# Full raw kernel for a segment-parallel GRU feeding a capacity-limited top-2 mixture of experts, hand-synchronised across five engines

A Trainium2 kernel in raw Bass, reviewed for correctness before it was run.

## The reference

~~~python
import numpy as np
import jax
import jax.numpy as jnp
def _softmax(x, axis=-1):
    return jax.nn.softmax(x, axis=axis)
def _gelu(x):
    return jax.nn.gelu(x, approximate=True)
def _silu(x):
    return jax.nn.silu(x)
def _sigmoid(x):
    return jax.nn.sigmoid(x)
def _layernorm(x, axis=-1, eps=1e-05):
    m = jnp.mean(x, axis=axis, keepdims=True)
    v = jnp.var(x, axis=axis, keepdims=True)
    return (x - m) / jnp.sqrt(v + eps)
def _scatter_add(tgt, idx, src, axis=0):
    return tgt.at[idx].add(src)
def _segment_sum(src, seg, n):
    return jax.ops.segment_sum(src, seg, n)
kernel_name = 'mk_adaln_ffn_d1_seqx_r4_d3d012'
def setup_inputs(seed: int=0):
    np.random.seed(seed)
    _w = jnp.asarray
    def _rec_inputs():
        import jax
        import jax.numpy as jnp
        _rk = jax.random.key(seed)
        x = -1.394e-06 + 0.9999 * jax.random.normal(jax.random.fold_in(_rk, 1), (4, 512, 512), jnp.float32)
        _lenS = 512 - jax.random.randint(jax.random.fold_in(_rk, 7), (4,), 0, max(1, 512 // 4) + 1, jnp.int32)
        _lenS2 = 512 - jax.random.randint(jax.random.fold_in(_rk, 8), (4,), 0, max(1, 512 // 4) + 1, jnp.int32)
        cond_2048 = -0.00499425 + 1.0058 * jax.random.normal(jax.random.fold_in(_rk, 11), (4, 512), jnp.float32)
        return (x, cond_2048)
    x, cond_2048 = _rec_inputs()
    def _L0_cond_setup():
        import jax, jax.numpy as jnp
        import numpy as np
        B, T, D = (16, 128, 512)
        key = jax.random.key(seed)
        k0, k1, k2, k3 = jax.random.split(key, 4)
        scale = 1.0 / np.sqrt(D)
        return {'initial_state': jax.random.normal(k0, (B, D), jnp.float32), 'inputs': jax.random.normal(k1, (B, T, D), jnp.float32), 'W_ih': jax.random.normal(k2, (D, 3 * D), jnp.float32) * scale, 'W_hh': jax.random.normal(k3, (D, 3 * D), jnp.float32) * scale, 'b_ih': jnp.zeros((3 * D,), jnp.float32), 'b_hh': jnp.zeros((3 * D,), jnp.float32)}
    _L0_cond_all = _L0_cond_setup()
    _L0_cond_in = {k: v for k, v in _L0_cond_all.items() if k in ('W_ih', 'W_hh', 'b_ih', 'b_hh')}
    del _L0_cond_all
    def _L0_ffn_setup():
        import jax, jax.numpy as jnp
        import numpy as np
        B, T, D, E, H = (4, 512, 512, 4, 2048)
        TOPK = 2
        CAPACITY_FACTOR = 1
        key = jax.random.key(seed)
        k0, k1, k2, k3 = jax.random.split(key, 4)
        x = jax.random.normal(k0, (B, T, D), dtype=jnp.float32)
        Wg = jax.random.normal(k1, (D, E), dtype=jnp.float32) * 0.02
        bg = jnp.zeros((E,), dtype=jnp.float32)
        W1 = jax.random.normal(k2, (E, D, H), dtype=jnp.float32) * (1.0 / np.sqrt(D))
        W2 = jax.random.normal(k3, (E, H, D), dtype=jnp.float32) * (1.0 / np.sqrt(H))
        return {'x': x, 'Wg': Wg, 'bg': bg, 'W1': W1, 'W2': W2}
    _L0_ffn_all = _L0_ffn_setup()
    _L0_ffn_in = {k: v for k, v in _L0_ffn_all.items() if k in ('Wg', 'bg', 'W1', 'W2')}
    del _L0_ffn_all
    return {'x': x, 'cond_2048': cond_2048, 'L0_cond_W_ih': _L0_cond_in['W_ih'], 'L0_cond_W_hh': _L0_cond_in['W_hh'], 'L0_cond_b_ih': _L0_cond_in['b_ih'], 'L0_cond_b_hh': _L0_cond_in['b_hh'], 'L0_ffn_Wg': _L0_ffn_in['Wg'], 'L0_ffn_bg': _L0_ffn_in['bg'], 'L0_ffn_W1': _L0_ffn_in['W1'], 'L0_ffn_W2': _L0_ffn_in['W2']}
def reference(x, cond_2048, L0_cond_W_ih, L0_cond_W_hh, L0_cond_b_ih, L0_cond_b_hh, L0_ffn_Wg, L0_ffn_bg, L0_ffn_W1, L0_ffn_W2):
    import jax
    import jax.numpy as jnp
    def _L0_cond_ref(initial_state, inputs, W_ih, W_hh, b_ih, b_hh):
        import jax, jax.numpy as jnp
        import numpy as np
        B, T, D = (16, 128, 512)
        def cell(h, x):
            gi = x @ W_ih + b_ih
            gh = h @ W_hh + b_hh
            i_r, i_z, i_n = jnp.split(gi, 3, axis=-1)
            h_r, h_z, h_n = jnp.split(gh, 3, axis=-1)
            r = jax.nn.sigmoid(i_r + h_r)
            z = jax.nn.sigmoid(i_z + h_z)
            n = jnp.tanh(i_n + r * h_n)
            h_new = (1.0 - z) * n + z * h
            return (h_new, h_new)
        xs = jnp.swapaxes(inputs, 0, 1)
        _, hs = jax.lax.scan(cell, initial_state, xs)
        return jnp.swapaxes(hs, 0, 1)
    def _L0_ffn_ref(x, Wg, bg, W1, W2):
        import jax, jax.numpy as jnp
        import numpy as np
        B, T, D, E, H = (4, 512, 512, 4, 2048)
        TOPK = 2
        CAPACITY_FACTOR = 1
        Bq, Tq, Dq = x.shape
        N = Bq * Tq
        capacity = int(N * CAPACITY_FACTOR / E)
        flat_x = x.reshape(N, Dq)
        logits = flat_x @ Wg + bg
        top_vals, top_idx = jax.lax.top_k(logits, TOPK)
        sparse = jnp.full_like(logits, -jnp.inf)
        sparse = sparse.at[jnp.arange(N)[:, None], top_idx].set(top_vals)
        probs = jax.nn.softmax(sparse, axis=-1)
        out = jnp.zeros_like(flat_x)
        for i in range(E):
            assigned = (top_idx == i).any(axis=-1)
            score = jnp.where(assigned, probs[:, i], -jnp.inf)
            sel_p, sel_idx = jax.lax.top_k(score, capacity)
            p = jnp.where(jnp.isfinite(sel_p), sel_p, 0.0)[:, None]
            tok = flat_x[sel_idx]
            h = jax.nn.gelu(tok @ W1[i], approximate=False)
            y = h @ W2[i] * p
            out = out.at[sel_idx].add(y)
        return out.reshape(Bq, Tq, Dq)
    x = x + _L0_ffn_ref(_L0_cond_ref(cond_2048, x, L0_cond_W_ih, L0_cond_W_hh, L0_cond_b_ih, L0_cond_b_hh), L0_ffn_Wg, L0_ffn_bg, L0_ffn_W1, L0_ffn_W2)
    return x
_drawn_inputs = setup_inputs
def setup_inputs(seed=0):
    import zlib
    import numpy as np
    out = dict(_drawn_inputs(seed))
    spreads = {'L0_cond_b_ih': (0.0, 0.1), 'L0_cond_b_hh': (0.0, 0.1), 'L0_ffn_bg': (0.0, 0.1)}
    factors = {'cond_2048': 3.948}
    for name, (base, spread) in spreads.items():
        noise = np.random.default_rng([zlib.crc32(name.encode()), seed]).standard_normal(out[name].shape)
        drawn = base * np.exp(spread * noise) if base else spread * noise
        out[name] = jnp.asarray(drawn.astype(out[name].dtype))
    for name, factor in factors.items():
        out[name] = (out[name] * factor).astype(out[name].dtype)
    return out
~~~

## The kernel

A first version; none has passed the check yet.

The kernel cuts each 512-step GRU sequence into 16 segments and runs all 64 segment columns together. A 20-step burn-in estimates the segment start states, and full sweeps then repeat until the starts agree or 16 rounds have run. The hidden states feed a router with a bitwise threshold search for the top 512 tokens per expert. Each expert gathers its tokens, runs two fp32 matmul layers with Gelu, and scatter-adds weighted rows onto an output preloaded with x.

~~~python
from contextlib import ExitStack
from types import SimpleNamespace
import numpy as np
import concourse.bass as bass
from concourse import mybir
ALU = mybir.AluOpType
ACT = mybir.ActivationFunctionType
AX = mybir.AxisListType
F32 = mybir.dt.float32
F16 = mybir.dt.float16
BF16 = mybir.dt.bfloat16
I32 = mybir.dt.int32
P = 128
SEG = 16
BURN = 20
TOL2 = float(2.0 ** -40)
SEARCH_BITS = 3
SEARCH_PASSES = 10
def gru_moe(nc, x, x_t, cond_t, w_ih, w_hh, b_ih, b_hh, wg, bg, w1, w2, hs_rows, out):
    NB, T, D = x.shape
    N = NB * T
    E, _, H = w1.shape
    CAP = N // E
    L = T // SEG
    COLS = NB * SEG
    KD = D // P
    KH = H // P
    NT = N // P
    NG = CAP // P
    ROW = D + E
    GCOLS = 512
    NC_ = N // GCOLS
    STEPS_C = GCOLS // COLS
    NCAND = 2 ** SEARCH_BITS
    assert COLS == 64 and KD == 4 and BURN % 2 == 0 and BURN <= L and NG == 4 and E == 4
    with ExitStack() as ctx:
        def sb(name, shape, dt=F32):
            return ctx.enter_context(nc.sbuf_tensor(name, shape, dt))
        def sem(name):
            return ctx.enter_context(nc.semaphore(name))
        ps = ctx.enter_context(nc.psum_tensor("ps", [P, 8, 512], F32))
        big = sb("big", [P, 3 * KD * N])
        wa = sb("wa", [P, KD * H])
        wb = sb("wb", [P, KD * 3 * D])
        hx = sb("hx", [P, KD * N])
        gi = big[:, :].rearrange("p (j g c) -> p j g c", j=KD, g=3)
        w2_sb = big[:, 0:KH * D].rearrange("p (k d) -> p k d", k=KH)
        hid = big[:, KH * D:KH * D + KH * CAP].rearrange("p (k c) -> p k c", k=KH)
        rows0 = KH * (D + CAP)
        rows = big[:, rows0:rows0 + 8 * ROW].rearrange("p (n d) -> p n d", n=8)
        later = [rows0 + 8 * ROW]
        def take(n):
            later[0] += n
            return big[:, later[0] - n:later[0]]
        tokrow = take(NG * ROW).rearrange("p (g d) -> p g d", g=NG)
        y = take(2 * D).rearrange("p (i d) -> p i d", i=2)
        later[0] -= 2 * D
        cmp4 = take(NT * E * E).rearrange("p (n e f) -> p n e f", n=NT, e=E)
        cmp5 = take(NT * E * E).rearrange("p (n e f) -> p n e f", n=NT, e=E)
        above = take(E * NCAND * NT).rearrange("p (e c n) -> p e c n", e=E, c=NCAND)
        wih_sb = wa[:, 0:KD * 3 * D].rearrange("p (k m) -> p k m", k=KD)
        w1_sb = wa[:, :].rearrange("p (k h) -> p k h", k=KD)
        whh_sb = wb[:, :].rearrange("p (k m) -> p k m", k=KD)
        slots = wb[:, 0:NT * CAP // 2].bitcast(F16).rearrange("p (n c) -> p n c", n=NT)
        tokT = wb[:, NT * CAP // 2:NT * CAP // 2 + KD * CAP].rearrange("p (k c) -> p k c", k=KD)
        xT = hx[:, :].rearrange("p (n k c) -> p n k c", n=NC_, k=KD)
        hsT = hx[:, :].rearrange("p (k c) -> p k c", k=KD)
        hsT_l = hx[:, :].rearrange("p (k c l) -> p k c l", k=KD, l=L)
        assert later[0] <= 3 * KD * N
        ident = sb("ident", [P, P])
        ones = sb("ones", [P, P])
        onesb = sb("onesb", [P, P], BF16)
        before = sb("before", [P, P], BF16)
        bih = sb("bih", [P, 12])
        bhh = sb("bhh", [P, 12])
        bsum = sb("bsum", [P, 12])
        h0 = sb("h0", [P, KD, NB])
        wg_sb = sb("wg_sb", [P, KD, E])
        bg_sb = sb("bg_sb", [P, E])
        state = sb("state", [P, 2, KD * COLS])
        start = sb("start", [P, KD * COLS])
        pre = sb("pre", [P, KD, 2, COLS])
        rz = sb("rz", [P, KD, 2, COLS])
        rn = sb("rn", [P, KD, COLS])
        cand_in = sb("cand_in", [P, KD, COLS])
        cand = sb("cand", [P, KD, COLS])
        zh = sb("zh", [P, KD, COLS])
        ocand = sb("ocand", [P, KD, COLS])
        dsq = sb("dsq", [P, KD * NB, SEG])
        hsq = sb("hsq", [P, KD * COLS])
        worst = sb("worst", [P, 4])
        flag = sb("flag", [P, SEG + 2], I32)
        lg = sb("lg", [P, NT, E])
        earlier = sb("earlier", [P, E, E])
        rank = sb("rank", [P, NT, E])
        lmax = sb("lmax", [P, NT])
        wsum = sb("wsum", [P, NT])
        prob = sb("prob", [P, NT, E])
        score = sb("score", [P, E, NT])
        steps_i = sb("steps_i", [P, SEARCH_PASSES, NCAND], I32)
        trial = sb("trial", [P, E, NCAND], I32)
        nabove = sb("nabove", [P, E, NCAND])
        keep = sb("keep", [P, E, NCAND])
        thr = sb("thr", [P, E])
        gt = sb("gt", [P, E, NT], BF16)
        eqp = sb("eqp", [P, E, 2 * NT], BF16)
        selp = sb("selp", [P, E, 2 * NT], BF16)
        fits = sb("fits", [P, E, NT], BF16)
        pos = sb("pos", [P, E, NT])
        slot_no = sb("slot_no", [P, CAP], F16)
        tok_id = sb("tok_id", [P, NT], F16)
        idx = sb("idx", [P, NG], I32)
        idx_out = sb("idx_out", [P, NG], I32)
        p_out = sb("p_out", [P, NG])
        state3 = [state[:, i, :].rearrange("p (k c) -> p k c", k=KD) for i in range(2)]
        state_s = state[:, 0, :].rearrange("p (kb s) -> p kb s", s=SEG)
        start_s = start[:, :].rearrange("p (kb s) -> p kb s", s=SEG)
        gate_ps = ps[:, 0:4, 0:3 * COLS].rearrange("p j (g c) -> p j g c", g=3)
        names = """small_loaded whh_loaded x_loaded out_init consts_pool consts_dve bias_ready
             gi_mm gi_ready h_ready gates_mm pre_ready sig_done rn_done
            candin_ready tanh_done ocand_done copied start_saved check_a worst_ready worst_mm flag_written flag_ready
            pe_read act_read pool_read gru_over logits_mm route turned rows_ready rows_free rows_stored exp_in exp_done
            prob_ready nabove_ready total_mm masks_ready eq_mm sel_ready pos_mm pos_ready slots_ready list_mm idx_ready
            gathered tok_turned tokT_ready ffn1_mm hid_ready ffn2_mm y_ready scattered latched w1_loaded w2_loaded
            tables""".split()
        s = {n: sem(n) for n in names}
        S = SimpleNamespace(**s, wih_loaded=[sem(f"wih_loaded_{g}") for g in range(3)])
        block = ctx.enter_context(nc.Block())
        whh_src = w_hh.rearrange("(k p) m -> p k m", p=P)
        wih_src = w_ih.rearrange("(k p) m -> p k m", p=P)
        w1_src = w1.rearrange("e (k p) h -> e p k h", p=P)
        w2_src = w2.rearrange("e (k p) d -> e p k d", p=P)
        rows_dst = hs_rows.rearrange("(n p) d -> n p d", p=P)
        @block.sync
        def _(sp):
            sp.dma_start(xT[:, 0, :, :], x_t[:, 0, :, :]).then_inc(S.x_loaded, 16)
            for g in range(3):
                sp.dma_start(wih_sb[:, :, g * D:(g + 1) * D], wih_src[:, :, g * D:(g + 1) * D]
                             ).then_inc(S.wih_loaded[g], 16)
            sp.wait_ge(S.x_loaded, 16)
            with sp.Fori(1, NC_) as c:
                sp.dma_start(xT[:, bass.ds(c, 1), :, :], x_t[:, bass.ds(c, 1), :, :]).then_inc(S.x_loaded, 16)
                sp.wait_ge(S.x_loaded, 16 * c + 16)
            for k in range(KD):
                sp.dma_start(whh_sb[:, k, :], whh_src[:, k, :]).then_inc(S.whh_loaded, 16)
            sp.dma_start(out.rearrange("b t d -> (b t) d"), x.rearrange("b t d -> (b t) d")).then_inc(S.out_init, 16)
            sp.wait_ge(S.gi_mm, 12 * NC_)
            for k in range(KD):
                sp.dma_start(w1_sb[:, k, :], w1_src[0, :, k, :]).then_inc(S.w1_loaded, 16)
            sp.wait_ge(S.gru_over, 1)
            for k in range(4):
                sp.dma_start(w2_sb[:, 4 * k:4 * k + 4, :], w2_src[0, :, 4 * k:4 * k + 4, :]).then_inc(S.w2_loaded, 16)
            for n in range(NT):
                sp.wait_ge(S.rows_ready, n + 1)
                if n == 0:
                    sp.wait_ge(S.prob_ready, 1)
                sp.dma_start(rows_dst[n], rows[:, n % 8, :]).then_inc(S.rows_stored, 16)
            with sp.Fori(1, E) as e:
                sp.wait_ge(S.ffn1_mm, KH * e)
                for k in range(KD):
                    sp.dma_start(w1_sb[:, k, :],
                                 w1_src[bass.ds(e, 1), :, k, :].rearrange("o p h -> (o p) h")).then_inc(S.w1_loaded, 16)
                sp.wait_ge(S.ffn2_mm, NG * e)
                for k in range(4):
                    sp.dma_start(w2_sb[:, 4 * k:4 * k + 4, :],
                                 w2_src[bass.ds(e, 1), :, 4 * k:4 * k + 4, :].rearrange("o p k d -> (o p) k d")
                                 ).then_inc(S.w2_loaded, 16)
            sp.wait_ge(S.out_init, 16)
            sp.wait_ge(S.rows_stored, 16 * NT)
            sp.wait_ge(S.scattered, 16 * NG * E)
        @block.tensor
        def _(pe):
            pe.wait_ge(S.consts_pool, 1)
            with pe.Fori(0, NC_) as c:
                pe.wait_ge(S.x_loaded, c * 16 + 16)
                for m in range(12):
                    if m >= 2:
                        pe.wait_ge(S.gi_ready, c * 12 + m - 1)
                    if m % 4 == 0:
                        pe.wait_ge(S.wih_loaded[m // 4], 16)
                    for k in range(KD):
                        mm = pe.matmul(ps[:, 2 + m % 2, :], wih_sb[:, k, m * P:(m + 1) * P],
                                       xT[:, bass.ds(c, 1), k, :].rearrange("p o c -> p (o c)"), start=(k == 0), stop=(k == KD - 1))
                    mm.then_inc(S.gi_mm, 1)
                pe.wait_ge(S.gi_ready, c * 12 + 12)
            def gates(src, base):
                have = [0]
                def part(j, ks):
                    for k in ks:
                        if k >= have[0]:
                            pe.wait_ge(S.h_ready, base + k + 1)
                            have[0] = k + 1
                        for g in range(3):
                            mm = pe.matmul(gate_ps[:, j, g, :], whh_sb[:, k, (4 * g + j) * P:(4 * g + j + 1) * P],
                                           state3[src][:, k, :], start=(k == 0 and g == 0), stop=(k == KD - 1),
                                           skip_group_check=True)
                    if ks[-1] == KD - 1:
                        mm.then_inc(S.gates_mm, 1)
                part(0, [0, 1])
                part(1, [0, 1])
                part(0, [2])
                part(1, [2])
                part(0, [3])
                part(1, [3])
                part(2, [0, 1, 2, 3])
                part(3, [0, 1, 2, 3])
            pe.wait_ge(S.whh_loaded, 16 * KD)
            with pe.Fori(0, BURN // 2) as i:
                for u in range(2):
                    gates(u, 8 * i + 4 * u)
            with pe.Fori(0, SEG) as r:
                pe.wait_ge(S.flag_ready, r + 1)
                pe.sem_inc(S.pe_read, 1)
                go = pe.value_load(flag[0:1, bass.ds(r, 1)])
                with pe.If(go > 0):
                    with pe.Fori(0, L // 2) as i:
                        for u in range(2):
                            gates(u, r * (4 * L + 4) + 8 * i + (4 * BURN + 4 + 4 * u))
                    pe.wait_ge(S.worst_ready, r + 1)
                    pe.matmul(ps[0:1, 4, 0:1], worst[:, 2:3], ones[:, 0:1], start=True, stop=True).then_inc(S.worst_mm, 1)
            pe.wait_ge(S.gru_over, 1)
            pe.wait_ge(S.small_loaded, 16 * 5)
            for n in range(NT):
                for k in range(KD):
                    mm = pe.matmul(ps[:, 5, n * E:(n + 1) * E], hsT[:, k, n * P:(n + 1) * P], wg_sb[:, k, :],
                                   start=(k == 0), stop=(k == KD - 1))
            mm.then_inc(S.logits_mm, 1)
            for n in range(NT):
                if n >= 2:
                    pe.wait_ge(S.rows_ready, n - 1)
                for k in range(KD):
                    mm = pe.transpose(ps[:, n % 2, k * P:(k + 1) * P], hsT[:, k, n * P:(n + 1) * P], ident[:, :])
                mm.then_inc(S.turned, 1)
            with pe.Fori(0, SEARCH_PASSES) as i:
                pe.wait_ge(S.nabove_ready, i + 1)
                pe.matmul(ps[:, 6, 0:E * NCAND], ones[:, :], nabove[:, :, :].rearrange("p e c -> p (e c)"),
                          start=True, stop=True).then_inc(S.total_mm, 1)
            def earlier_count(bank, maskp, more):
                o = ps[:, bank, 0:E * NT].rearrange("p (e n) -> p e n", e=E)
                pe.matmul(o, before[:, :], maskp[:, :, NT:2 * NT], start=True, stop=False)
                for d in range(1, NT):
                    mm = pe.matmul(o, onesb[:, :], maskp[:, :, NT - d:2 * NT - d], start=False,
                                   stop=(d == NT - 1 and not more))
                if more:
                    for n in range(NT):
                        mm = pe.matmul(o, onesb[:, :], gt[:, :, n:n + 1].to_broadcast([P, E, NT]), start=False,
                                       stop=(n == NT - 1))
                return mm
            pe.wait_ge(S.masks_ready, 1)
            earlier_count(7, eqp, True).then_inc(S.eq_mm, 1)
            pe.wait_ge(S.sel_ready, 1)
            earlier_count(7, selp, False).then_inc(S.pos_mm, 1)
            def token_list(e):
                pe.wait_ge(S.slots_ready, NT * e + NT)
                for n in range(NT):
                    for g in range(NG):
                        mm = pe.matmul(ps[:, 6, g:g + 1], slots[:, n, g * P:(g + 1) * P], tok_id[:, n:n + 1],
                                       start=(n == 0 and g == 0), stop=(n == NT - 1), skip_group_check=True)
                mm.then_inc(S.list_mm, 1)
            def turn_tokens(e):
                pe.wait_ge(S.gathered, 16 * NG * e + 16 * NG)
                for g in range(NG):
                    if g >= 2:
                        pe.wait_ge(S.tokT_ready, NG * e + g - 1)
                    for k in range(KD):
                        mm = pe.transpose(ps[:, 4 + g % 2, k * P:(k + 1) * P], tokrow[:, g, k * P:(k + 1) * P],
                                          ident[:, :])
                    mm.then_inc(S.tok_turned, 1)
            def expert(e, last):
                pe.wait_ge(S.tokT_ready, NG * e + NG)
                pe.wait_ge(S.w1_loaded, 16 * KD * e + 16 * KD)
                for m in range(KH):
                    if m >= 2:
                        pe.wait_ge(S.hid_ready, KH * e + m - 1)
                    for k in range(KD):
                        mm = pe.matmul(ps[:, m % 2, :], w1_sb[:, k, m * P:(m + 1) * P], tokT[:, k, :],
                                       start=(k == 0), stop=(k == KD - 1))
                    mm.then_inc(S.ffn1_mm, 1)
                if not last:
                    token_list(e + 1)
                pe.wait_ge(S.hid_ready, KH * e + KH)
                pe.wait_ge(S.w2_loaded, 64 * e + 64)
                for g in range(NG):
                    if g >= 2:
                        pe.wait_ge(S.y_ready, NG * e + g - 1)
                    for k in range(KH):
                        mm = pe.matmul(ps[:, 2 + g % 2, :], hid[:, k, g * P:(g + 1) * P], w2_sb[:, k, :],
                                       start=(k == 0), stop=(k == KH - 1))
                    mm.then_inc(S.ffn2_mm, 1)
                    if g == 1 and not last:
                        turn_tokens(e + 1)
                pe.wait_ge(S.y_ready, NG * e + NG)
            token_list(0)
            turn_tokens(0)
            with pe.Fori(0, E - 1) as e:
                expert(e, False)
            expert(E - 1, True)
        @block.scalar
        def _(act):
            act.dma_start(bih[:, :], b_ih).then_inc(S.small_loaded, 16)
            act.dma_start(bhh[:, :], b_hh).then_inc(S.small_loaded, 16)
            act.dma_start(h0[:, :, :], cond_t).then_inc(S.small_loaded, 16)
            act.dma_start(wg_sb[:, :, :], wg).then_inc(S.small_loaded, 16)
            act.dma_start(bg_sb[:, :], bg.rearrange("(o e) -> o e", o=1).to_broadcast([P, E])).then_inc(S.small_loaded, 16)
            act.wait_ge(S.consts_dve, 1)
            act.activation(cand[:, 0, 0:1], ones[:, 0:1], ACT.Sigmoid).then_inc(S.tables, 1)
            act.wait_ge(S.tables, 1)
            def step(base):
                def sig(j):
                    act.wait_ge(S.pre_ready, base + j + 1)
                    act.activation(rz[:, j, :, :], pre[:, j, :, :], ACT.Sigmoid).then_inc(S.sig_done, 1)
                def tanh(j):
                    act.wait_ge(S.candin_ready, base + j + 1)
                    act.activation(cand[:, j, :], cand_in[:, j, :], ACT.Tanh).then_inc(S.tanh_done, 1)
                for f, j in ((sig, 0), (sig, 1), (tanh, 0), (tanh, 1), (sig, 2), (tanh, 2), (sig, 3), (tanh, 3)):
                    f(j)
            with act.Fori(0, BURN // 2) as i:
                for u in range(2):
                    step(8 * i + 4 * u)
            with act.Fori(0, SEG) as r:
                act.wait_ge(S.flag_ready, r + 1)
                act.sem_inc(S.act_read, 1)
                go = act.value_load(flag[0:1, bass.ds(r, 1)])
                with act.If(go > 0):
                    with act.Fori(0, L // 2) as i:
                        for u in range(2):
                            step(4 * L * r + 8 * i + (4 * BURN + 4 * u))
            for n in range(NT):
                act.wait_ge(S.turned, n + 1)
                if n == 0:
                    act.wait_ge(S.gru_over, 1)
                if n >= 8:
                    act.wait_ge(S.rows_stored, 16 * NT // 2)
                act.copy(rows[:, n % 8, 0:D], ps[:, n % 2, :]).then_inc(S.rows_free, 1)
                if n == 3:
                    act.wait_ge(S.exp_in, 1)
                    act.activation(prob[:, :, :], lg[:, :, :], ACT.Exp).then_inc(S.exp_done, 1)
            def gelu(e):
                for m in range(KH):
                    act.wait_ge(S.ffn1_mm, KH * e + m + 1)
                    act.activation(hid[:, m, :], ps[:, m % 2, :], ACT.Gelu).then_inc(S.hid_ready, 1)
            with act.Fori(0, E) as e:
                gelu(e)
        @block.gpsimd
        def _(pool):
            pool.memset(ident[:, :], 0.0).then_inc(S.pool_read, 1)
            pool.wait_ge(S.pool_read, 1)
            pool.affine_select(out=ident[:, :], in_=ident[:, :], compare_op=ALU.not_equal, fill=1.0, base=0,
                               pattern=[[-1, P]], channel_multiplier=1).then_inc(S.consts_pool, 1)
            pool.memset(before[:, :], 0.0).then_inc(S.pool_read, 1)
            pool.wait_ge(S.pool_read, 2)
            pool.affine_select(out=before[:, :], in_=before[:, :], compare_op=ALU.is_ge, fill=1.0, base=0,
                               pattern=[[-1, P]], channel_multiplier=1).then_inc(S.consts_pool, 1)
            pool.iota(slot_no[:, :], [[1, CAP]], base=0, channel_multiplier=0,
                      allow_small_or_imprecise_dtypes=True).then_inc(S.consts_pool, 1)
            pool.iota(tok_id[:, :], [[P, NT]], base=0, channel_multiplier=1,
                      allow_small_or_imprecise_dtypes=True).then_inc(S.consts_pool, 1)
            pool.memset(earlier[:, :, :], 0.0).then_inc(S.pool_read, 1)
            pool.wait_ge(S.pool_read, 3)
            pool.affine_select(out=earlier[:, :, :], in_=earlier[:, :, :], compare_op=ALU.is_ge, fill=1.0, base=0,
                               pattern=[[-1, E], [1, E]], channel_multiplier=0).then_inc(S.consts_pool, 1)
            pool.memset(worst[:, 3:4], 0.0).then_inc(S.copied, 2)
            with pool.Fori(0, SEG) as r:
                pool.wait_ge(S.flag_ready, r + 1)
                pool.sem_inc(S.pool_read, 1)
                go = pool.value_load(flag[0:1, bass.ds(r, 1)])
                with pool.If(go > 0):
                    with pool.Fori(0, L // 2) as i:
                        for u in range(2):
                            pool.wait_ge(S.h_ready, r * (4 * L + 4) + 8 * i + (4 * BURN + 8 + 4 * u))
                            pool.tensor_copy(
                                hsT_l[:, :, :, bass.ds(2 * i + u, 1)].rearrange("p k c o -> p k (c o)"),
                                state3[1 - u]).then_inc(S.copied, 1)
            def gather(e):
                pool.wait_ge(S.idx_ready, e + 1)
                for g in range(NG):
                    pool.indirect_dma_start(
                        out=tokrow[:, g, :], out_offset=None, in_=hs_rows,
                        in_offset=bass.IndirectOffsetOnAxis(ap=idx[:, g:g + 1], axis=0)).then_inc(S.gathered, 16)
            def scatter(e):
                for g in range(NG):
                    pool.wait_ge(S.y_ready, NG * e + g + 1)
                    pool.indirect_dma_start(
                        out=out.rearrange("b t d -> (b t) d"),
                        out_offset=bass.IndirectOffsetOnAxis(ap=idx_out[:, g:g + 1], axis=0),
                        in_=y[:, g % 2, :], in_offset=None, compute_op=ALU.add).then_inc(S.scattered, 16)
            pool.wait_ge(S.rows_stored, 16 * NT)
            pool.wait_ge(S.out_init, 16)
            gather(0)
            with pool.Fori(0, E - 1) as e:
                pool.wait_ge(S.latched, e + 1)
                gather(e + 1)
                scatter(e)
            scatter(E - 1)
        @block.vector
        def _(dve):
            dve.memset(ones[:, :], 1.0).then_inc(S.consts_dve, 1)
            dve.memset(onesb[:, :], 1.0)
            dve.memset(flag[:, :], 0)
            dve.memset(eqp[:, :, 0:NT], 0.0)
            dve.memset(selp[:, :, 0:NT], 0.0)
            dve.memset(state[:, 0, :], 0.0).then_inc(S.h_ready, 4)
            dve.wait_ge(S.small_loaded, 16 * 5)
            dve.tensor_tensor(bsum[:, 0:8], bih[:, 0:8], bhh[:, 0:8], ALU.add)
            dve.tensor_copy(bsum[:, 8:12], bih[:, 8:12]).then_inc(S.bias_ready, 1)
            dve.wait_ge(S.bias_ready, 1)
            with dve.Fori(0, NC_) as c:
                for m in range(12):
                    dve.wait_ge(S.gi_mm, c * 12 + m + 1)
                    dve.tensor_scalar(gi[:, m % 4, m // 4, bass.ds(c * GCOLS, GCOLS)], ps[:, 2 + m % 2, :],
                                      bsum[:, m:m + 1], None, ALU.add).then_inc(S.gi_ready, 1)
            dve.wait_ge(S.gi_ready, 12 * NC_)
            def step(src, l, base, wait_copy):
                col = l * COLS
                def pre_rz(j):
                    dve.wait_ge(S.gates_mm, base + j + 1)
                    dve.tensor_tensor(pre[:, j, :, :], gate_ps[:, j, 0:2, :], gi[:, j, 0:2, bass.ds(col, COLS)],
                                      ALU.add).then_inc(S.pre_ready, 1)
                def candidate_in(j):
                    dve.wait_ge(S.sig_done, base + j + 1)
                    dve.scalar_tensor_tensor(rn[:, j, :], gate_ps[:, j, 2, :], bhh[:, 8 + j:9 + j], rz[:, j, 0, :],
                                             ALU.add, ALU.mult).then_inc(S.rn_done, 1)
                    dve.tensor_tensor(zh[:, j, :], rz[:, j, 1, :], state3[src][:, j, :], ALU.mult)
                    dve.wait_ge(S.rn_done, base + j + 1)
                    dve.tensor_tensor(cand_in[:, j, :], rn[:, j, :], gi[:, j, 2, bass.ds(col, COLS)],
                                      ALU.add).then_inc(S.candin_ready, 1)
                def blend(j):
                    dve.wait_ge(S.tanh_done, base + j + 1)
                    dve.scalar_tensor_tensor(ocand[:, j, :], rz[:, j, 1, :], -1.0, cand[:, j, :],
                                             ALU.add, ALU.mult).then_inc(S.ocand_done, 1)
                    if j == 0 and wait_copy is not None:
                        dve.wait_ge(S.copied, wait_copy)
                    dve.wait_ge(S.ocand_done, base + j + 1)
                    dve.tensor_tensor(state3[1 - src][:, j, :], zh[:, j, :], ocand[:, j, :],
                                      ALU.subtract).then_inc(S.h_ready, 1)
                pre_rz(0)
                pre_rz(1)
                candidate_in(0)
                candidate_in(1)
                blend(0)
                blend(1)
                pre_rz(2)
                candidate_in(2)
                pre_rz(3)
                blend(2)
                candidate_in(3)
                blend(3)
            def next_start(count):
                dve.tensor_copy(start_s[:, :, 1:SEG], state_s[:, :, 0:SEG - 1]).then_inc(S.start_saved, 1)
                dve.wait_ge(S.start_saved, count)
                dve.tensor_copy(state[:, 0, :], start[:, :]).then_inc(S.h_ready, 4)
            with dve.Fori(0, BURN // 2) as i:
                for u in range(2):
                    step(u, 2 * i + (L - BURN + u), 8 * i + 4 * u, None)
            dve.wait_ge(S.h_ready, 4 * BURN + 4)
            dve.tensor_copy(start_s[:, :, 0:1], h0[:, :, :].rearrange("p k b -> p (k b)").unsqueeze(2))
            next_start(1)
            dve.memset(flag[:, 0:1], 1).then_inc(S.flag_written, 1)
            dve.wait_ge(S.flag_written, 1)
            dve.sem_inc(S.flag_ready, 1)
            with dve.Fori(0, SEG) as r:
                dve.wait_ge(S.flag_ready, r + 1)
                dve.sem_inc(S.consts_dve, 1)
                go = dve.value_load(flag[0:1, bass.ds(r, 1)])
                with dve.If(go > 0):
                    with dve.Fori(0, L // 2) as i:
                        for u in range(2):
                            step(u, 2 * i + u, 4 * L * r + 8 * i + (4 * BURN + 4 * u), L * r + 2 * i + (u + 1))
                    dve.wait_ge(S.h_ready, r * (4 * L + 4) + (4 * BURN + 4 + 4 * L))
                    dve.tensor_tensor(dsq[:, :, 0:SEG - 1], state_s[:, :, 0:SEG - 1], start_s[:, :, 1:SEG],
                                      ALU.subtract).then_inc(S.check_a, 1)
                    dve.tensor_tensor(hsq[:, :], state[:, 0, :], state[:, 0, :], ALU.mult).then_inc(S.check_a, 1)
                    dve.wait_ge(S.check_a, 6 * r + 2)
                    dve.tensor_tensor(dsq[:, :, 0:SEG - 1], dsq[:, :, 0:SEG - 1], dsq[:, :, 0:SEG - 1],
                                      ALU.mult).then_inc(S.check_a, 1)
                    dve.tensor_reduce(worst[:, 1:2], hsq[:, :], AX.X, ALU.max).then_inc(S.check_a, 1)
                    dve.wait_ge(S.check_a, 6 * r + 4)
                    dve.tensor_reduce(worst[:, 0:1], dsq[:, :, 0:SEG - 1], AX.XY, ALU.max).then_inc(S.check_a, 1)
                    dve.wait_ge(S.check_a, 6 * r + 5)
                    dve.scalar_tensor_tensor(worst[:, 2:3], worst[:, 1:2], TOL2, worst[:, 0:1],
                                             ALU.mult, ALU.is_lt).then_inc(S.worst_ready, 1)
                    dve.wait_ge(S.copied, L * r + (L + 2))
                    next_start(r + 2)
                    dve.wait_ge(S.worst_mm, r + 1)
                    dve.tensor_copy(flag[0:1, bass.ds(r + 1, 1)], ps[0:1, 4, 0:1]).then_inc(S.check_a, 1)
                    dve.wait_ge(S.check_a, 6 * r + 6)
                    dve.sem_inc(S.flag_written, 1)
                dve.sem_inc(S.flag_ready, 1)
            dve.sem_inc(S.gru_over, 1)
            dve.wait_ge(S.consts_pool, 5)
            dve.wait_ge(S.logits_mm, 1)
            done = [0]
            def link(ins):
                done[0] += 1
                ins.then_inc(S.route, 1)
                dve.wait_ge(S.route, done[0])
            lgp = ps[:, 5, 0:NT * E].rearrange("p (n e) -> p n e", n=NT)
            mine = lg[:, :, :].unsqueeze(3).to_broadcast([P, NT, E, E])
            other = lg[:, :, :].unsqueeze(2).to_broadcast([P, NT, E, E])
            link(dve.tensor_tensor(lg[:, :, :], lgp, bg_sb[:, :].unsqueeze(1).to_broadcast([P, NT, E]), ALU.add))
            dve.tensor_tensor(cmp4[:, :, :, :], other, mine, ALU.is_gt)
            dve.tensor_tensor(cmp5[:, :, :, :], other, mine, ALU.is_equal)
            link(dve.tensor_reduce(lmax[:, :], lg[:, :, :], AX.X, ALU.max))
            link(dve.tensor_tensor(cmp5[:, :, :, :], cmp5[:, :, :, :],
                                   earlier[:, :, :].unsqueeze(1).to_broadcast([P, NT, E, E]), ALU.mult))
            dve.tensor_tensor(lg[:, :, :], lg[:, :, :], lmax[:, :].unsqueeze(2).to_broadcast([P, NT, E]),
                              ALU.subtract).then_inc(S.exp_in, 1)
            link(dve.tensor_tensor(cmp4[:, :, :, :], cmp4[:, :, :, :], cmp5[:, :, :, :], ALU.add))
            link(dve.tensor_reduce(rank[:, :, :], cmp4[:, :, :, :], AX.X, ALU.add))
            dve.wait_ge(S.exp_done, 1)
            link(dve.scalar_tensor_tensor(prob[:, :, :], rank[:, :, :], 2.0, prob[:, :, :], ALU.is_lt, ALU.mult))
            link(dve.tensor_reduce(wsum[:, :], prob[:, :, :], AX.X, ALU.add))
            link(dve.reciprocal(wsum[:, :], wsum[:, :]))
            link(dve.tensor_tensor(prob[:, :, :], prob[:, :, :], wsum[:, :].unsqueeze(2).to_broadcast([P, NT, E]),
                                   ALU.mult))
            dve.tensor_copy(score[:, :, :], prob[:, :, :].rearrange("p n e -> p e n"))
            link(dve.memset(thr[:, :], 0.0))
            for n in range(NT):
                dve.wait_ge(S.rows_free, n + 1)
                ins = dve.tensor_copy(rows[:, n % 8, D:ROW], prob[:, n, :])
                ins.then_inc(S.rows_ready, 1)
                if n == 0:
                    dve.sem_inc(S.prob_ready, 1)
            for i in range(SEARCH_PASSES):
                shift = SEARCH_BITS * (SEARCH_PASSES - 1 - i)
                for c in range(NCAND):
                    ins = dve.memset(steps_i[:, i, c:c + 1], c << shift)
            link(ins)
            with dve.Fori(0, SEARCH_PASSES) as i:
                base = done[0]
                dve.tensor_tensor(trial[:, :, :], thr[:, :].bitcast(I32).unsqueeze(2).to_broadcast([P, E, NCAND]),
                                  steps_i[:, bass.ds(i, 1), :].to_broadcast([P, E, NCAND]),
                                  ALU.bitwise_or).then_inc(S.route, 1)
                dve.wait_ge(S.route, 4 * i + (base + 1))
                dve.tensor_tensor(above[:, :, :, :], score[:, :, :].unsqueeze(2).to_broadcast([P, E, NCAND, NT]),
                                  trial[:, :, :].bitcast(F32).unsqueeze(3).to_broadcast([P, E, NCAND, NT]),
                                  ALU.is_ge).then_inc(S.route, 1)
                dve.wait_ge(S.route, 4 * i + (base + 2))
                dve.tensor_reduce(nabove[:, :, :], above[:, :, :, :], AX.X, ALU.add).then_inc(S.nabove_ready, 1)
                dve.wait_ge(S.total_mm, i + 1)
                dve.scalar_tensor_tensor(keep[:, :, :], ps[:, 6, 0:E * NCAND].rearrange("p (e c) -> p e c", e=E),
                                         float(CAP), trial[:, :, :].bitcast(F32), ALU.is_ge,
                                         ALU.mult).then_inc(S.route, 1)
                dve.wait_ge(S.route, 4 * i + (base + 3))
                dve.tensor_reduce(thr[:, :], keep[:, :, :], AX.X, ALU.max).then_inc(S.route, 1)
                dve.wait_ge(S.route, 4 * i + (base + 4))
            done[0] += 4 * SEARCH_PASSES
            thr_b = thr[:, :].unsqueeze(2).to_broadcast([P, E, NT])
            ps7 = ps[:, 7, 0:E * NT].rearrange("p (e n) -> p e n", e=E)
            dve.tensor_tensor(gt[:, :, :], score[:, :, :], thr_b, ALU.is_gt)
            link(dve.tensor_tensor(eqp[:, :, NT:2 * NT], score[:, :, :], thr_b, ALU.is_equal))
            dve.sem_inc(S.masks_ready, 1)
            dve.wait_ge(S.eq_mm, 1)
            link(dve.scalar_tensor_tensor(fits[:, :, :], ps7, float(CAP), eqp[:, :, NT:2 * NT], ALU.is_lt, ALU.mult))
            link(dve.tensor_tensor(selp[:, :, NT:2 * NT], fits[:, :, :], gt[:, :, :], ALU.add))
            dve.sem_inc(S.sel_ready, 1)
            dve.wait_ge(S.pos_mm, 1)
            link(dve.scalar_tensor_tensor(pos[:, :, :], ps7, 1.0, selp[:, :, NT:2 * NT], ALU.add, ALU.mult))
            link(dve.tensor_scalar(pos[:, :, :], pos[:, :, :], -1.0, None, ALU.add))
            def one_hot(e):
                for n in range(NT):
                    dve.tensor_scalar(slots[:, n, :], slot_no[:, :], pos[:, bass.ds(e, 1), n:n + 1].rearrange("p o n -> p (o n)"),
                                      None, ALU.is_equal).then_inc(S.slots_ready, 1)
            def make_idx(e):
                dve.wait_ge(S.list_mm, e + 1)
                dve.tensor_copy(idx[:, :], ps[:, 6, 0:NG]).then_inc(S.idx_ready, 1)
            def tokens_T(e):
                for g in range(NG):
                    dve.wait_ge(S.tok_turned, NG * e + g + 1)
                    dve.tensor_copy(tokT[:, :, g * P:(g + 1) * P],
                                    ps[:, 4 + g % 2, :].rearrange("p (k c) -> p k c", k=KD)).then_inc(S.tokT_ready, 1)
            def latch(e):
                dve.tensor_copy(idx_out[:, :], idx[:, :])
                dve.tensor_copy(p_out[:, :], tokrow[:, :, bass.ds(D + e, 1)].rearrange("p g o -> p (g o)")
                                ).then_inc(S.latched, 1)
                dve.wait_ge(S.latched, e + 1)
            def weigh(e, g):
                dve.wait_ge(S.ffn2_mm, NG * e + g + 1)
                if g >= 2:
                    dve.wait_ge(S.scattered, 16 * NG * e + 16 * (g - 1))
                dve.tensor_scalar(y[:, g % 2, :], ps[:, 2 + g % 2, :], p_out[:, g:g + 1], None,
                                  ALU.mult).then_inc(S.y_ready, 1)
            one_hot(0)
            make_idx(0)
            tokens_T(0)
            latch(0)
            with dve.Fori(0, E - 1) as e:
                one_hot(e + 1)
                make_idx(e + 1)
                weigh(e, 0)
                weigh(e, 1)
                tokens_T(e + 1)
                weigh(e, 2)
                weigh(e, 3)
                dve.wait_ge(S.scattered, 16 * NG * e + 16 * NG)
                latch(e + 1)
            for g in range(NG):
                weigh(E - 1, g)
def laid_out(inputs):
    x = np.asarray(inputs['x'])
    nb, t, d = x.shape
    kd, steps = d // P, t // SEG
    x_t = x.reshape(nb * SEG, steps, kd, P).transpose(3, 2, 1, 0).reshape(P, kd, -1, 512).transpose(0, 2, 1, 3)
    return {
        'x': x,
        'x_t': x_t,
        'cond_t': np.asarray(inputs['cond_2048']).reshape(nb, kd, P).transpose(2, 1, 0),
        'w_ih': inputs['L0_cond_W_ih'],
        'w_hh': inputs['L0_cond_W_hh'],
        'b_ih': np.asarray(inputs['L0_cond_b_ih']).reshape(-1, P).T,
        'b_hh': np.asarray(inputs['L0_cond_b_hh']).reshape(-1, P).T,
        'wg': np.asarray(inputs['L0_ffn_Wg']).reshape(kd, P, -1).transpose(1, 0, 2),
        'bg': inputs['L0_ffn_bg'],
        'w1': inputs['L0_ffn_W1'],
        'w2': inputs['L0_ffn_W2'],
    }
def kernel(**inputs):
    import concourse.bacc as bacc
    from concourse.bass_utils import run_bass_kernel_spmd
    nc = bacc.Bacc("TRN2", target_bir_lowering=False, num_devices=1)
    arrays, args = {}, []
    for name, a in laid_out(inputs).items():
        a = np.ascontiguousarray(a)
        arrays[f"in_{name}"] = a
        args.append(nc.dram_tensor(f"in_{name}", a.shape, mybir.dt.from_np(a.dtype), kind="ExternalInput").ap())
    shape = inputs['x'].shape
    experts = inputs['L0_ffn_Wg'].shape[1]
    hs_rows = nc.dram_tensor("hs_rows", (shape[0] * shape[1], shape[2] + experts), F32, kind="Internal").ap()
    out = nc.dram_tensor("out_0", shape, F32, kind="ExternalOutput").ap()
    gru_moe(nc, *args, hs_rows, out)
    r = run_bass_kernel_spmd(nc, [arrays], core_ids=[0])
    return r.results[0]["out_0"]
~~~

## The check

The check is the build for the chip, then a run in the instruction-level simulator with its race detector on. The run must end, and the outputs must be finite and agree with the reference within bounds. The ways it can end:

A. it passes
B. a data race: two accesses to the same memory (SBUF, PSUM or DRAM) that nothing orders, a PSUM bank conflict among them
C. a semaphore race: a wait that different increments can meet, or an increment or clear that is not ordered with a wait and can change what the wait sees
D. deadlock or hang: instructions wait on each other for ever, whether the build finds the cycle, the simulator stops, or the run times out
E. NaN or inf turns up in an output or on the way
F. wrong values: finite, but they differ from the reference by more than the check allows
G. a read of memory that was never written or still holds another tile's data, or an access out of bounds
H. the build refuses the kernel: no space, an operand or instruction that the hardware rules do not allow, or a check of the builder such as low-precision accumulation
I. the chip stops the program with an error

## The review, before the run

**GRU hidden-state count (`h_ready`).** The initial `dve.memset(state[:, 0, :], 0.0)` adds 4, the 20 burn-in steps add 80, and `next_start(1)` adds 4. Round 0 therefore begins at 88. Step t of the round ends at 92 + 4t, and a 32-step round ends at 216. Each later round adds 4L+4 = 132.
- PE is right. Its base is `4 * BURN + 4 + 4 * u` = 84, and it waits for 85 to 88, which is exactly the output of `next_start`.
- Pool is not. It waits for `r * (4 * L + 4) + 8 * i + (4 * BURN + 8 + 4 * u)`, which is 88 at t = 0, and then copies `state3[1 - u]`. That buffer is the destination of step t, complete only at 92 + 4t.
- The other side does not close the gap. `blend(0)` of step t waits for `copied` ≥ L·r + t + 1. Since `copied` starts at 2, that proves only copy t−2. At t = 0 the Pool memset alone satisfies it.
- So Pool's read of `state[1]` and the DVE write of `state[1]` in the same step are unordered. In practice the copy takes the state from two steps earlier.

**End of round on DVE.** `dve.wait_ge(S.h_ready, r * (4 * L + 4) + (4 * BURN + 4 + 4 * L))` waits for 212, while the last four blends raise the count from 212 to 216. `dsq` and `hsq` then read `state[0]` with the last of those writes, `blend(3)`'s, still unproven. The Trainium skill's VectorE page says program order does not make a same-engine read-after-write safe. This is a second unordered pair, also short by 4.

**Routing handshake.** This is a separate fault, later in time.
- PE's transpose n = 2 waits for `S.rows_ready` ≥ 1.
- DVE raises `rows_ready` only after `dve.wait_ge(S.exp_done, 1)`.
- ACT raises `exp_done` only after copying tile 3, which needs `turned` ≥ 4.
- `turned` stops at 2, because PE is held at n = 2.

The bank-reuse wait should follow ACT's copy (`rows_free`). As written, the cycle is closed, and the run would stop here if it got this far.

**Scatter.** `weigh(e, 2)` waits for `scattered` ≥ 64e + 16 with two scatters in flight on one semaphore. The skill's DMA page warns that such a partial count can mix completions. This is weak, but it comes after the faults above.

**Checked and safe:**
- gi phase: banks 2 and 3 alternate under `gi_ready` ≥ 12c + m − 1, and each x chunk load is serialised on `x_loaded`.
- Gate banks: `start` is set only at k = 0, g = 0, so the other gates overwrite cleared bits. The next step writes bank 0 or 1 only after `blend(0)`, and bank 2 or 3 only after `blend(3)`.
- sig/tanh ordering: ACT's order agrees with DVE's order, with four increments per step on each semaphore.
- Flags: columns 0 to 16 of 18 are used and all are zeroed first. `flag_ready` reaches 17, and skipped rounds stay contiguous.
- `rows_stored` ≥ 128: only eight stores can have been issued at that point, so the count means all eight.
- Space: about 184 KiB of large buffers plus about 20 KiB of small ones. The overlay in `big` ends at 23,600 of 24,576 words.
- Layouts: `x_t` columns are step-major, and `hsT_l` restores token order. Token ids up to 2047 are exact in fp16.
- Router: tie masks, threshold bits and slot positions follow the reference's selection. Slot order does not matter for an add.
- Weight reloads wait for `ffn1_mm` and `ffn2_mm` totals, and consumers wait for full load totals.

**Least trusted place:** Pool's `h_ready` wait before the copy into `hsT_l`. It runs in round 0, well before the routing cycle, and has no other ordering behind it. The main alternative is a detector that credits the increments that happened to have arrived, or reports only at the end. The routing stall would then be seen first.

Chances: A 1%, B 70%, C 2%, D 18%, E 1%, F 3%, G 1%, H 4%, I 0%.

Forecast: B

## The result

The version failed with a data race.

~~~text
RaceCondition: Single-core race (core 0)
WRITE(state) without proper synchronization with prior op READ(state) which is Pool instruction #15, but this WRITE is only synchronized with Pool instructions through #14.
Prior Instruction I-1629 :  PL TensorCopy out=[dt.float32@hx_set:R[Pool_tmp_1634][[8192, 128], [32, 256]]] in=[dt.float32@state_set+256:[[512, 128], [1, 256]]]  update:S[copied]++1
Current Instruction I-2181 : DVE TensorTensor wait:S[ocand_done]>=R[DVE_tmp_2127] out=[dt.float32@state_set+256:[[512, 128], [1, 64]]] in=[dt.float32@zh_set:[[256, 128], [1, 64]], dt.float32@ocand_set:[[256, 128], [1, 64]]] op=AluOpType.subtract  update:S[h_ready]++1
~~~

## The repair

A later version passed the same check. Against the failing version:

~~~diff
--- before.py
+++ after.py
@@ -48,13 +48,12 @@
         hid = big[:, KH * D:KH * D + KH * CAP].rearrange("p (k c) -> p k c", k=KH)
         rows0 = KH * (D + CAP)
         rows = big[:, rows0:rows0 + 8 * ROW].rearrange("p (n d) -> p n d", n=8)
+        y = big[:, rows0:rows0 + NG * D].rearrange("p (g d) -> p g d", g=NG)
         later = [rows0 + 8 * ROW]
         def take(n):
             later[0] += n
             return big[:, later[0] - n:later[0]]
         tokrow = take(NG * ROW).rearrange("p (g d) -> p g d", g=NG)
-        y = take(2 * D).rearrange("p (i d) -> p i d", i=2)
-        later[0] -= 2 * D
         cmp4 = take(NT * E * E).rearrange("p (n e f) -> p n e f", n=NT, e=E)
         cmp5 = take(NT * E * E).rearrange("p (n e f) -> p n e f", n=NT, e=E)
         above = take(E * NCAND * NT).rearrange("p (e c n) -> p e c n", e=E, c=NCAND)
@@ -119,10 +118,10 @@
         names = """small_loaded whh_loaded x_loaded out_init consts_pool consts_dve bias_ready
              gi_mm gi_ready h_ready gates_mm pre_ready sig_done rn_done
             candin_ready tanh_done ocand_done copied start_saved check_a worst_ready worst_mm flag_written flag_ready
-            pe_read act_read pool_read gru_over logits_mm route turned rows_ready rows_free rows_stored exp_in exp_done
+            gru_over logits_mm route turned rows_ready rows_copied rows_stored exp_in exp_done
             prob_ready nabove_ready total_mm masks_ready eq_mm sel_ready pos_mm pos_ready slots_ready list_mm idx_ready
             gathered tok_turned tokT_ready ffn1_mm hid_ready ffn2_mm y_ready scattered latched w1_loaded w2_loaded
-            tables""".split()
+            tables sp_waited pool_waited dve_waited pe_waited act_waited pool_consts""".split()
         s = {n: sem(n) for n in names}
         S = SimpleNamespace(**s, wih_loaded=[sem(f"wih_loaded_{g}") for g in range(3)])
         block = ctx.enter_context(nc.Block())
@@ -137,10 +136,9 @@
             for g in range(3):
                 sp.dma_start(wih_sb[:, :, g * D:(g + 1) * D], wih_src[:, :, g * D:(g + 1) * D]
                              ).then_inc(S.wih_loaded[g], 16)
-            sp.wait_ge(S.x_loaded, 16)
-            with sp.Fori(1, NC_) as c:
-                sp.dma_start(xT[:, bass.ds(c, 1), :, :], x_t[:, bass.ds(c, 1), :, :]).then_inc(S.x_loaded, 16)
-                sp.wait_ge(S.x_loaded, 16 * c + 16)
+            for n in range(1, NC_):
+                sp.wait_ge(S.x_loaded, 16 * n)
+                sp.dma_start(xT[:, n, :, :], x_t[:, n, :, :]).then_inc(S.x_loaded, 16)
             for k in range(KD):
                 sp.dma_start(whh_sb[:, k, :], whh_src[:, k, :]).then_inc(S.whh_loaded, 16)
             sp.dma_start(out.rearrange("b t d -> (b t) d"), x.rearrange("b t d -> (b t) d")).then_inc(S.out_init, 16)
@@ -157,10 +155,12 @@
                 sp.dma_start(rows_dst[n], rows[:, n % 8, :]).then_inc(S.rows_stored, 16)
             with sp.Fori(1, E) as e:
                 sp.wait_ge(S.ffn1_mm, KH * e)
+                sp.sem_inc(S.sp_waited, 1)
                 for k in range(KD):
                     sp.dma_start(w1_sb[:, k, :],
                                  w1_src[bass.ds(e, 1), :, k, :].rearrange("o p h -> (o p) h")).then_inc(S.w1_loaded, 16)
                 sp.wait_ge(S.ffn2_mm, NG * e)
+                sp.sem_inc(S.sp_waited, 1)
                 for k in range(4):
                     sp.dma_start(w2_sb[:, 4 * k:4 * k + 4, :],
                                  w2_src[bass.ds(e, 1), :, 4 * k:4 * k + 4, :].rearrange("o p k d -> (o p) k d")
@@ -210,7 +210,7 @@
                     gates(u, 8 * i + 4 * u)
             with pe.Fori(0, SEG) as r:
                 pe.wait_ge(S.flag_ready, r + 1)
-                pe.sem_inc(S.pe_read, 1)
+                pe.sem_inc(S.pe_waited, 1)
                 go = pe.value_load(flag[0:1, bass.ds(r, 1)])
                 with pe.If(go > 0):
                     with pe.Fori(0, L // 2) as i:
@@ -227,7 +227,7 @@
             mm.then_inc(S.logits_mm, 1)
             for n in range(NT):
                 if n >= 2:
-                    pe.wait_ge(S.rows_ready, n - 1)
+                    pe.wait_ge(S.rows_copied, n - 1)
                 for k in range(KD):
                     mm = pe.transpose(ps[:, n % 2, k * P:(k + 1) * P], hsT[:, k, n * P:(n + 1) * P], ident[:, :])
                 mm.then_inc(S.turned, 1)
@@ -319,7 +319,7 @@
                     step(8 * i + 4 * u)
             with act.Fori(0, SEG) as r:
                 act.wait_ge(S.flag_ready, r + 1)
-                act.sem_inc(S.act_read, 1)
+                act.sem_inc(S.act_waited, 1)
                 go = act.value_load(flag[0:1, bass.ds(r, 1)])
                 with act.If(go > 0):
                     with act.Fori(0, L // 2) as i:
@@ -331,7 +331,7 @@
                     act.wait_ge(S.gru_over, 1)
                 if n >= 8:
                     act.wait_ge(S.rows_stored, 16 * NT // 2)
-                act.copy(rows[:, n % 8, 0:D], ps[:, n % 2, :]).then_inc(S.rows_free, 1)
+                act.copy(rows[:, n % 8, 0:D], ps[:, n % 2, :]).then_inc(S.rows_copied, 1)
                 if n == 3:
                     act.wait_ge(S.exp_in, 1)
                     act.activation(prob[:, :, :], lg[:, :, :], ACT.Exp).then_inc(S.exp_done, 1)
@@ -343,36 +343,37 @@
                 gelu(e)
         @block.gpsimd
         def _(pool):
-            pool.memset(ident[:, :], 0.0).then_inc(S.pool_read, 1)
-            pool.wait_ge(S.pool_read, 1)
+            pool.memset(ident[:, :], 0.0).then_inc(S.pool_consts, 1)
+            pool.wait_ge(S.pool_consts, 1)
             pool.affine_select(out=ident[:, :], in_=ident[:, :], compare_op=ALU.not_equal, fill=1.0, base=0,
                                pattern=[[-1, P]], channel_multiplier=1).then_inc(S.consts_pool, 1)
-            pool.memset(before[:, :], 0.0).then_inc(S.pool_read, 1)
-            pool.wait_ge(S.pool_read, 2)
+            pool.memset(before[:, :], 0.0).then_inc(S.pool_consts, 1)
+            pool.wait_ge(S.pool_consts, 2)
             pool.affine_select(out=before[:, :], in_=before[:, :], compare_op=ALU.is_ge, fill=1.0, base=0,
                                pattern=[[-1, P]], channel_multiplier=1).then_inc(S.consts_pool, 1)
             pool.iota(slot_no[:, :], [[1, CAP]], base=0, channel_multiplier=0,
                       allow_small_or_imprecise_dtypes=True).then_inc(S.consts_pool, 1)
             pool.iota(tok_id[:, :], [[P, NT]], base=0, channel_multiplier=1,
                       allow_small_or_imprecise_dtypes=True).then_inc(S.consts_pool, 1)
-            pool.memset(earlier[:, :, :], 0.0).then_inc(S.pool_read, 1)
-            pool.wait_ge(S.pool_read, 3)
+            pool.memset(earlier[:, :, :], 0.0).then_inc(S.pool_consts, 1)
+            pool.wait_ge(S.pool_consts, 3)
             pool.affine_select(out=earlier[:, :, :], in_=earlier[:, :, :], compare_op=ALU.is_ge, fill=1.0, base=0,
                                pattern=[[-1, E], [1, E]], channel_multiplier=0).then_inc(S.consts_pool, 1)
             pool.memset(worst[:, 3:4], 0.0).then_inc(S.copied, 2)
             with pool.Fori(0, SEG) as r:
                 pool.wait_ge(S.flag_ready, r + 1)
-                pool.sem_inc(S.pool_read, 1)
+                pool.sem_inc(S.pool_waited, 1)
                 go = pool.value_load(flag[0:1, bass.ds(r, 1)])
                 with pool.If(go > 0):
                     with pool.Fori(0, L // 2) as i:
                         for u in range(2):
-                            pool.wait_ge(S.h_ready, r * (4 * L + 4) + 8 * i + (4 * BURN + 8 + 4 * u))
+                            pool.wait_ge(S.h_ready, r * (4 * L + 4) + 8 * i + (4 * BURN + 12 + 4 * u))
                             pool.tensor_copy(
                                 hsT_l[:, :, :, bass.ds(2 * i + u, 1)].rearrange("p k c o -> p k (c o)"),
                                 state3[1 - u]).then_inc(S.copied, 1)
             def gather(e):
                 pool.wait_ge(S.idx_ready, e + 1)
+                pool.sem_inc(S.pool_waited, 1)
                 for g in range(NG):
                     pool.indirect_dma_start(
                         out=tokrow[:, g, :], out_offset=None, in_=hs_rows,
@@ -380,15 +381,17 @@
             def scatter(e):
                 for g in range(NG):
                     pool.wait_ge(S.y_ready, NG * e + g + 1)
+                    pool.sem_inc(S.pool_waited, 1)
                     pool.indirect_dma_start(
                         out=out.rearrange("b t d -> (b t) d"),
                         out_offset=bass.IndirectOffsetOnAxis(ap=idx_out[:, g:g + 1], axis=0),
-                        in_=y[:, g % 2, :], in_offset=None, compute_op=ALU.add).then_inc(S.scattered, 16)
+                        in_=y[:, g, :], in_offset=None, compute_op=ALU.add).then_inc(S.scattered, 16)
             pool.wait_ge(S.rows_stored, 16 * NT)
             pool.wait_ge(S.out_init, 16)
             gather(0)
             with pool.Fori(0, E - 1) as e:
                 pool.wait_ge(S.latched, e + 1)
+                pool.sem_inc(S.pool_waited, 1)
                 gather(e + 1)
                 scatter(e)
             scatter(E - 1)
@@ -460,13 +463,13 @@
             dve.sem_inc(S.flag_ready, 1)
             with dve.Fori(0, SEG) as r:
                 dve.wait_ge(S.flag_ready, r + 1)
-                dve.sem_inc(S.consts_dve, 1)
+                dve.sem_inc(S.dve_waited, 1)
                 go = dve.value_load(flag[0:1, bass.ds(r, 1)])
                 with dve.If(go > 0):
                     with dve.Fori(0, L // 2) as i:
                         for u in range(2):
                             step(u, 2 * i + u, 4 * L * r + 8 * i + (4 * BURN + 4 * u), L * r + 2 * i + (u + 1))
-                    dve.wait_ge(S.h_ready, r * (4 * L + 4) + (4 * BURN + 4 + 4 * L))
+                    dve.wait_ge(S.h_ready, r * (4 * L + 4) + (4 * BURN + 8 + 4 * L))
                     dve.tensor_tensor(dsq[:, :, 0:SEG - 1], state_s[:, :, 0:SEG - 1], start_s[:, :, 1:SEG],
                                       ALU.subtract).then_inc(S.check_a, 1)
                     dve.tensor_tensor(hsq[:, :], state[:, 0, :], state[:, 0, :], ALU.mult).then_inc(S.check_a, 1)
@@ -516,7 +519,7 @@
             dve.tensor_copy(score[:, :, :], prob[:, :, :].rearrange("p n e -> p e n"))
             link(dve.memset(thr[:, :], 0.0))
             for n in range(NT):
-                dve.wait_ge(S.rows_free, n + 1)
+                dve.wait_ge(S.rows_copied, n + 1)
                 ins = dve.tensor_copy(rows[:, n % 8, D:ROW], prob[:, n, :])
                 ins.then_inc(S.rows_ready, 1)
                 if n == 0:
@@ -576,9 +579,7 @@
                 dve.wait_ge(S.latched, e + 1)
             def weigh(e, g):
                 dve.wait_ge(S.ffn2_mm, NG * e + g + 1)
-                if g >= 2:
-                    dve.wait_ge(S.scattered, 16 * NG * e + 16 * (g - 1))
-                dve.tensor_scalar(y[:, g % 2, :], ps[:, 2 + g % 2, :], p_out[:, g:g + 1], None,
+                dve.tensor_scalar(y[:, g, :], ps[:, 2 + g % 2, :], p_out[:, g:g + 1], None,
                                   ALU.mult).then_inc(S.y_ready, 1)
             one_hot(0)
             make_idx(0)
~~~

## Which parts matter

Each of these was run through the same check:

- the repair without its part at lines 376 to 392 (from `for g in range(NG):`) of the failing version: gave wrong values ("output 0 (4, 512, 512): relative error 1.396e-01 (under 2e-2 is asked for); farthest at (2, 32, 405): -4.2891435623168945 for 0.3740292191505432")

## Why

**What the tool reports.** The prior READ is a Pool copy from `state_set+256`, 256 columns wide, into `hx`. That is the `u = 0` body of Pool's round loop, `state3[1 - u]` = `state[1]`. The current WRITE is a DVE subtract into the first 64 columns of `state[1]`. That is `blend(0)` with `src` 0, the even step of a pair. Both lie in the sweep rounds, because Pool makes no such copy during burn-in.

**The arithmetic.** The first memset adds 4 to `h_ready`, the 20 burn-in steps add 80 and `next_start(1)` adds 4. Round 0 therefore starts at 88, and step t is complete at 92 + 4t. Pool waits for

`r * (4 * L + 4) + 8 * i + (4 * BURN + 8 + 4 * u)`

which is 88 + 4t for r = 0. That is the count when step t begins. Each full round adds 132, so every round is short by 4.

So copy t may start before step t has written the buffer it copies, and the tool shows the READ coming first. Against Pool's copies, the write is then held only by `wait_copy`, `L * r + 2 * i + (u + 1)`, or t + 1 in round 0. `copied` starts at 2, so this proves copy t−2 and no later copy. That guard is right for the intended scheme, since step t overwrites the state that copy t−2 took. It cannot protect a copy that runs one step early.

Step 0 is the earliest pair that fits. The tool's #14 and #15 are not counted out to a trip here.

**What removes it.** The change of Pool's wait to `4 * BURN + 12 + 4 * u` does. Copy t now follows all four blends of step t, and the unchanged `copied` guard orders the later overwrite after copy t. This is a cure: Pool now also copies the right state. Applying this line alone was not run.

**Other faults the repair mends, not in this message:**
- The end-of-round wait goes from `4 * BURN + 4 + 4 * L` (212) to `4 * BURN + 8 + 4 * L` (216 = 88 + 128). The old number left the last blend, `blend(3)` of the final step, unproven before `dsq` and `hsq` read `state[0]`.
- PE's transposes now wait for `rows_copied` in place of `rows_ready`. In code order, PE at transpose n = 2 waited for `rows_ready` ≥ 1. DVE raises that only after `exp_done`. ACT raises `exp_done` only after tile 3, which needs `turned` ≥ 4. PE had raised `turned` only twice, so the cycle was closed. The failing run stopped before this, so the hang itself is by reading, not run.
- `y` becomes four slots over `rows`, and the partial `scattered` wait goes.

**The partial run.** Without the part at lines 376 to 392, Pool scatters from `y[:, g % 2, :]` while DVE writes `y[:, g, :]`. Tiles 2 and 3 then come from the wrong slots, which explains the relative error of 1.396e-01. The part also holds three added `pool.sem_inc(S.pool_waited, 1)` lines, which no wait reads. The run shows that the DVE side of the `y` change is wrong without the Pool side. It does not show that the old two-slot `y` failed.

**Unrelated to the race.** These are the semaphore renames, the unrolled x load and the added `sem_inc` lines; no line waits on `sp_waited`, `pool_waited`, `dve_waited`, `pe_waited` or `act_waited`. Why they were needed, if at all, is not shown.

## On a chip

Yes, harm is to be expected. The Trainium skill's "Trainium Architecture — The Big Picture" says engines run in parallel and meet only through semaphores, and by the code's counts nothing holds Pool's copy behind the step it should copy. It could store the state of two steps earlier in `hsT`, or a mixture. By the routing cycle read above, this version would then stop before any expert ran; with only that cycle mended, it would route and transform wrong hidden states. No chip run is shown.

## The review in hindsight

The review was right in letter and place. The deciding step was counting `h_ready` with real numbers instead of checking that the formula has the right shape: "88 at t = 0", against a destination "complete only at 92 + 4t". PE's nearly identical wait, at base 84, was counted beside it, which showed that 85 to 88 is the start state and not the output of step 0.

The second decisive step was asking whether the reverse semaphore closed the gap. "Since `copied` starts at 2, that proves only copy t−2" is exactly why the tool's DVE write is not ordered after the Pool read.

It also placed the routing cycle later in time and so did not choose D, although that cycle is real by the code. The 212 against 216 finding, the `rows_free` remedy (renamed `rows_copied`) and the doubt about the partial `scattered` count all match changes in the repair. No real flaw shows in the part that decided the forecast.

## What to carry to other kernels

When several engines wait on one running count, write down its value at the start and end of the first trip, and check each wait against the value at which its own data is complete. A consumer that is one step early can also defeat a correct reuse guard, because that guard proves only the copy it was counted for; here the error surfaced as a write racing an earlier read. When a buffer's slot count changes, change the index in both the writer and the reader: the run with only one side changed gave wrong values.
